# Transformer layer: causal self-attention, cross-attention and top-2 mixture of experts

A Trainium2 kernel in raw Bass, and a series of changes to it. Each change is traced through the code, then its result is given.

The kernel processes four batches of 256 tokens through layer norm, rotary self-attention, cross-attention and an expert feed-forward stage. `plan` produces one list `steps`, and the sync, GpSimd, VectorE, ScalarE and TensorE blocks each walk that list and emit their own part of each step that has one for them. Queries and keys are split into three BF16 parts, stacked by DMA into `stackQ` and `stackK`, and multiplied into PSUM banks of `psA` and `psB`; small products share the two banks of `psM`. Everything is ordered by hand-placed semaphores: pairs such as `a_full`/`a_taken` and `misc_full`/`misc_taken` hand banks over, `parts_*` count split parts, and `q_in`/`k_in` count DMA transfers in sixteens.

## The inputs

The reference program's inputs, by name, type and shape:

~~~text
x: float32 [4, 256, 128]
ctx_1024: float32 [4, 256, 128]
L0_attn_Wq: float32 [128, 128]
L0_attn_Wk: float32 [128, 128]
L0_attn_Wv: float32 [128, 128]
L0_attn_Wo: float32 [128, 128]
L0_xattn_W_kv: float32 [128, 256]
L0_xattn_W_q: float32 [128, 128]
L0_xattn_W_proj: float32 [128, 128]
L0_xattn_b_proj: float32 [128]
L0_ffn_gate_w: float32 [128, 8]
L0_ffn_w1: float32 [8, 128, 512]
L0_ffn_b1: float32 [8, 512]
L0_ffn_w2: float32 [8, 512, 128]
L0_ffn_b2: float32 [8, 128]
~~~

## The kernel

This version passes the check below. Parts that the changes do not touch are left out, as marked.

~~~python
from contextlib import ExitStack
import concourse.bass as bass
from concourse import mybir
ALU = mybir.AluOpType
ACT = mybir.ActivationFunctionType
AX_X = mybir.AxisListType.X
F32 = mybir.dt.float32
BF16 = mybir.dt.bfloat16
U32 = mybir.dt.uint32
NB, S, D = 4, 256, 128
P = 128
NT = S // P
NH, HD = 16, 8
NG, GH = 4, 4
NE, TOPK, FF = 8, 2, 512
NC = FF // P
NPART = 3
BLOCK = NPART * HD
ROWS = NPART * BLOCK
NFILL = NPART * NPART
MAXROW = ROWS
VW = 32
VC = HD + 1
SCALE = float(HD) ** -0.5
EPS = 1e-5
NHID = 4
UP_EARLY = 8
WARM = 16
MASKED = -2.0 ** 100
FFN_STEPS = ((-11, "u0"), (-10, "u1"), (-9, "u2"), (-8, "u3"), (-4, "u4"), (-3, "u5"), (-2, "u6"), (-1, "u7"),
             (1, "g0 g1"), (2, "d0 g2 d1"), (3, "d2 g3"), (4, "g4 g5 d3 d4"), (5, "s0 g6 g7 d5"), (6, "u8 d6"),
             (8, "d7 u9 d8"), (9, "s1 u10 d9 u11 d10 d11 s2"),
             (10, "u12 u13 d12 u14 d13 u15 d14 d15 s3"))
LAG = 11
NJOB = 2 * NB
GRP_UNITS = (3, 4)
def plan():
    extra = {}
    def put(half, *step):
        extra.setdefault(half, []).append(step)
    start = [("ln_stats", 0, 0), ("ln_apply", 0, 0), ("ln_turn", 0, 0), ("ln_stats", 0, 1), ("ln_apply", 0, 1),
             ("ln_stats", 0, 2), ("ln_stats", 0, 3), ("constants", 0, 0), ("qk_self", 0, 0), ("ln_turn", 0, 1),
             ("qk_cast", 0, 0), ("qk_self", 0, 1), ("ln_apply", 0, 2), ("ln_apply", 0, 3), ("stack_fill", 0, 0),
             ("stack_fill", 0, 1), ("keep_warm", 0, 0)]
    put(0, "ln_turn", 0, 2)
    put(1, "ln_turn", 0, 3)
    put(1, "qk_self", 0, 2)
    put(2, "ctx_turn", 1, 0)
    put(2, "v_self", 0, 0)
    put(3, "k_cross", 1, 0)
    put(3, "ctx_turn", 1, 1)
    put(4, "k_cross", 1, 1)
    put(4, "v_cross", 1, 0)
    put(5, "qk_self", 0, 3)
    put(5, "v_cross", 1, 1)
    put(6, "ctx_turn", 1, 2)
    put(7, "k_cross", 1, 2)
    put(7, "ctx_turn", 1, 3)
    put(8, "k_cross", 1, 3)
    put(9, "v_cross", 1, 2)
    put(10, "v_cross", 1, 3)
    for b, half in ((2, 7), (3, 12)):
        put(half, "stack_write", 0, b)
        put(half + 1, "stack_read", 0, b)
    for b in range(NB):
        put(16 + 3 * b, "k_split", 1, b)
        put(17 + 3 * b, "stack_write_k", 1, b)
    for b in range(1, NB):
        put(8 * b + 1, "v_self", 0, b)
    for j in range(NJOB):
        s, b = divmod(j, NB)
        n = 2 * NG * j
        put(n + 2 * NG, "max_rows", s, b)
        m = n + LAG + 10
        put(m, "o_turn", s, b)
        put(m + 1, "o_back", s, b)
        put(m + 2, "o_proj", s, b)
        put(m + 2, "ln_stats", s + 1, b)
        put(m + 3, "ln_apply", s + 1, b)
        put(m + 4, "ln_turn", s + 1, b)
        if s == 0:
            put(m, "stack_read_k", 1, b)
# ... lines 83 to 135 left out
def a_units_until(job):
    return sum(NG * GRP_UNITS[j // NB] for j in range(job + 1))
def b_units_until(group):
    return sum(GRP_UNITS[n // (NG * NB)] for n in range(group + 1))
def build(nc, x, ctx_in, w_self, w_cross, b_proj, rope, gate_w, w1_biases, w2, out):
    steps, a_total, b_total = plan()
    use = {(st["kind"], st["s"], st["b"]): st["misc"] for st in steps if st["misc"]}
    scratch = nc.dram_tensor("scratch", [2, NB, 2, NPART, P, S], BF16).ap()
    with ExitStack() as ctx:
        def sb(name, shape, dt=F32):
            return ctx.enter_context(nc.sbuf_tensor(name, shape, dt))
        def sem(name):
            return ctx.enter_context(nc.semaphore(name))
        def sems(name, n=NB):
            return [sem(f"{name}{i}") for i in range(n)]
# ... lines 151 to 180 left out
        V = sb("V", [P, 2, NB, NT, NH, VC])
        negmax = sb("negmax", [P, NB, NH, NT])
        maxT = sb("maxT", [NT * NH, NB, 2, P], BF16)
        E = sb("E", [P, 3, GH, NT, S])
# ... lines 185 to 192 left out
        NW = 6
        w1s = sb("w1s", [P, NW, FF + NC])
        w2s = sb("w2s", [P, NW, NC, D])
        psA = ctx.enter_context(nc.psum_tensor("psA", [P, 2, 512], F32))
        psB = ctx.enter_context(nc.psum_tensor("psB", [P, 2, 512], F32))
        psV = ctx.enter_context(nc.psum_tensor("psV", [P, 2, 512], F32))
        psM = ctx.enter_context(nc.psum_tensor("psM", [P, 2, 512], F32))
        def up_bank(q):
            if q < UP_EARLY:
                return psA[:, q % 2]
            return (psA[:, 0], psA[:, 1], psB[:, 0], psB[:, 1])[(q - UP_EARLY) % 4]
        def sum_bank(b):
            return psV[:, b % 2]
        x_in, ctx_loaded = sems("x_in"), sem("ctx_loaded")
        wQK_in, wVO_in, wC_in, rope_in = sem("wQK_in"), sem("wVO_in"), sem("wC_in"), sem("rope_in")
        gate_in, bproj_in = sem("gate_in"), sem("bproj_in")
        ident_set, consts, v_init, v_zeroed = sem("ident_set"), sem("consts"), sem("v_init"), sem("v_zeroed")
        ones16_set, ones_in = sem("ones16_set"), sem("ones_in")
        misc_full, misc_taken = sems("misc_full", 2), sems("misc_taken", 2)
        var_ready, rstd_ready, xn_ready = sem("var_ready"), sem("rstd_ready"), sem("xn_ready")
        parts_k_self, parts_q_self = sems("parts_k_self"), sems("parts_q_self")
        scr_k_self, scr_q_self = sems("scr_k_self"), sems("scr_q_self")
        parts_k, parts_q, scr_k = sems("parts_k"), sems("parts_q"), sems("scr_k")
        rope_first, qk_full = sem("rope_first"), sem("qk_full")
        first_sum, first_rest = sem("first_sum"), sem("first_rest")
        q_in, k_in, maxrow_in = sems("q_in"), sems("k_in"), sems("maxrow_in")
        a_full, a_taken = sem("a_full"), sem("a_taken")
        b_full, b_taken = sem("b_full"), sem("b_taken")
        v_full, v_taken = sem("v_full"), sem("v_taken")
        probs_ready = sem("probs_ready")
        seqrep, bias_added = sem("seqrep"), sem("bias_added")
        chosen, weights_ready = sem("chosen"), sem("weights_ready")
        b2_in, bias2_added = sems("b2_in"), sem("bias2_added")
        w1_in, w2_in, w2_scaled = sems("w1_in", NW), sems("w2_in", NW), sem("w2_scaled")
        up_full, gelu_done, down_done = sem("up_full"), sem("gelu_done"), sem("down_done")
        up_taken, y_taken = sem("up_taken"), sem("y_taken")
        stored = sem("stored")
        dve_own, pool_own = sem("dve_own"), sem("pool_own")
        block = ctx.enter_context(nc.Block())
        @block.sync
        def _(sp):
            for b in range(NB):
                sp.dma_start(res[:, b], x[b].rearrange("(t p) d -> p t d", p=P)).then_inc(x_in[b], 16)
                if b == 0:
                    sp.dma_start(wQK[:, :, :], w_self[:, 0:2, :]).then_inc(wQK_in, 16)
                    sp.dma_start(rope_sb[:, :, :], rope).then_inc(rope_in, 16)
            sp.dma_start(ctx_tok[:, :, :, :],
                         ctx_in.rearrange("b (t p) d -> p (b t) d", p=P)).then_inc(ctx_loaded, 16)
# ... lines 241 to 243 left out
            sp.dma_start(bproj[:, :], b_proj.partition_broadcast(P)).then_inc(bproj_in, 16)
            def write_parts(s, b, which, src, done):
                sp.dma_start(scratch[s, b, which].rearrange("i p t -> p i t"), src).then_inc(done, 16)
            def read_q(s, b):
                src = scratch[s, b, 0]
                thrice = bass.AP(src.tensor, src.offset, [[NH * S, NPART * HD], [0, NPART], [1, NH * S]])
                sp.dma_start(stackQ[0:ROWS, b], thrice).then_inc(q_in[b], 16)
            def fill_k(b, i, r, ready):
                sp.wait_ge(ready, r + 1)
                sp.dma_start(stackK[i * BLOCK + r:(i + 1) * BLOCK:NPART, b], parts[:, b, 1, r]).then_inc(k_in[b], 16)
            def fill_q(b, i, r, ready):
                sp.wait_ge(ready, i + 1)
                sp.dma_start(stackQ[i * BLOCK + r:(i + 1) * BLOCK:NPART, b], parts[:, b, 0, i]).then_inc(q_in[b], 16)
            def read_k(s, b):
                src = scratch[s, b, 1]
                by_part = bass.AP(src.tensor, src.offset, [[NH * S, HD], [P * S, NPART], [1, NH * S]])
                for i in range(NPART):
                    r = i * NPART * HD
                    sp.dma_start(stackK[r:r + NPART * HD, b], by_part).then_inc(k_in[b], 16)
            sp.wait_ge(ones16_set, 1)
            for i in range(2):
                half = ones16[i * P // 2:(i + 1) * P // 2, :]
                sp.dma_start(stackK[MAXROW + i:MAXROW + i + 1].rearrange("o b h t -> o (b h) t"),
                             half).then_inc(ones_in, 16)
            for st in steps:
                kind, s, b = st["kind"], st["s"], st["b"]
# ... lines 270 to 277 left out
                if kind == "stack_write" and s == 0:
                    sp.wait_ge(parts_k_self[b], NPART)
                    write_parts(0, b, 1, parts[:, b, 1], scr_k_self[b])
                    sp.wait_ge(parts_q_self[b], NPART)
                    write_parts(0, b, 0, parts[:, b, 0], scr_q_self[b])
                if kind == "stack_read" and s == 0:
# ... lines 284 to 287 left out
                if kind == "stack_write_k":
                    sp.wait_ge(parts_k[b], NPART)
                    write_parts(s, b, 1, parts_ctx[:, b], scr_k[b])
                if kind == "stack_read_k":
# ... lines 292 to 294 left out
                if kind == "max_rows":
                    sp.wait_ge(misc_taken[st["misc"][0][0]], st["misc"][0][1])
                    for i in range(2):
                        sp.dma_start(stackQ[MAXROW + i:MAXROW + i + 1, b].rearrange("o h (t q) -> o (h t) q", t=NT),
# ... lines 299 to 322 left out
        def _(pool):
            own = [0]
            def then(ins):
                own[0] += 1
                ins.then_inc(pool_own, 1)
                pool.wait_ge(pool_own, own[0])
            def split(src, dst, ready):
                pool.tensor_copy(dst[:, 0], src).then_inc(ready, 1)
                pool.wait_ge(ready, 1)
                then(pool.tensor_tensor(src, src, dst[:, 0], ALU.subtract))
                pool.tensor_copy(dst[:, 1], src).then_inc(ready, 1)
                pool.wait_ge(ready, 2)
                pool.tensor_tensor(dst[:, 2], src, dst[:, 1], ALU.subtract).then_inc(ready, 1)
            def constants():
                pool.memset(euler[:, :], 2.718281828459045).then_inc(consts, 1)
                then(pool.memset(ident16[:, :], 0.0))
                pool.affine_select(out=ident16[:, :], in_=ident16[:, :], compare_op=ALU.not_equal, fill=1.0, base=0,
                                   pattern=[[-1, P]], channel_multiplier=1).then_inc(consts, 1)
                for m, sign in ((mask16, 1), (mask16T, -1)):
                    then(pool.memset(m[:, :, :], 0.0))
                    pool.affine_select(out=m[:, :, :], in_=m[:, :, :], compare_op=ALU.is_ge, fill=MASKED, base=0,
                                       pattern=[[0, GH], [-sign, P]], channel_multiplier=sign).then_inc(consts, 1)
            then(pool.memset(neg_half[:, :], -0.5))
            then(pool.memset(ident[:, :], 0.0))
# ... lines 347 to 349 left out
            pool.memset(V[:, :, :, :, :, HD:VC].rearrange("p w b t h o -> p (w b t) (h o)"), 1.0).then_inc(v_init, 1)
            pool.memset(ones[:, :], 1.0).then_inc(consts, 1)
            def rsqrt_var(n, b):
                pool.wait_ge(var_ready, n + 1)
                then(pool.tensor_scalar(rstd[:, b, :], mv[:, b, :, 1], EPS, None, ALU.add))
                pool.tensor_tensor(rstd[:, b, :], rstd[:, b, :], neg_half[:, :], ALU.pow).then_inc(rstd_ready, 1)
                pool.wait_ge(rstd_ready, n + 1)
            for st in steps:
                kind, s, b, g, misc = st["kind"], st["s"], st["b"], st["g"], st["misc"]
                if kind == "ln_stats":
                    rsqrt_var(st["norm"], b)
                if kind == "constants":
                    constants()
                if kind == "qk_self" and b >= 2:
                    for bank, k in misc:
                        pool.wait_ge(misc_taken[bank], k)
                    for w, ready in ((1, parts_k_self[b]), (0, parts_q_self[b])):
                        cs, sn = rot[:, b % 2, 0, w], rot[:, b % 2, 1, w]
                        then(pool.tensor_tensor(cs, cs, sn, ALU.add))
                        split(cs, parts[:, b, w], ready)
                if kind == "q_cross":
                    if b == 0:
                        pool.wait_ge(bproj_in, 16)
                    pool.wait_ge(xn_ready, NB + b + 1)
                    pool.tensor_tensor(res[:, b], res[:, b],
                                       bproj[:, :].rearrange("p (o d) -> p o d", o=1).to_broadcast([P, NT, D]),
                                       ALU.add).then_inc(bias_added, 1)
                if kind == "k_split":
                    for bank, k in use[("k_cross", s, b)]:
                        pool.wait_ge(misc_taken[bank], k)
                    split(kc[:, b], parts_ctx[:, b], parts_k[b])
                if kind == "route":
                    bank, k = misc[0]
                    pool.wait_ge(misc_taken[bank], k)
                    pool.tensor_tensor(small[:, b, 1, 0:1], euler[:, 0:1], small[:, b, 0, 0:1],
                                       ALU.pow).then_inc(probs_ready, 1)
                if kind == "moe_up" and s == 0 and g == 0:
                    pool.wait_ge(weights_ready, b + 1)
                    pool.wait_ge(b2_in[b], 16 * TOPK)
                    for k in range(TOPK):
                        then(pool.tensor_scalar(b2all[:, k], b2all[:, k], small[:, b, 6, k:k + 1], None, ALU.mult))
                    then(pool.tensor_tensor(b2all[:, 0], b2all[:, 0], b2all[:, 1], ALU.add))
                    both = b2all[:, 0:1, :].to_broadcast([P, NT, D])
                    pool.tensor_tensor(res[:, b], res[:, b], both, ALU.add).then_inc(bias2_added, 1)
        @block.vector
        def _(dve):
            own = [0]
            def then(ins):
                own[0] += 1
                ins.then_inc(dve_own, 1)
                dve.wait_ge(dve_own, own[0])
            def split(src, dst, ready):
                dve.tensor_copy(dst[:, 0], src).then_inc(ready, 1)
                dve.wait_ge(ready, 1)
                then(dve.tensor_tensor(src, src, dst[:, 0], ALU.subtract))
                dve.tensor_copy(dst[:, 1], src).then_inc(ready, 1)
                dve.wait_ge(ready, 2)
                dve.tensor_tensor(dst[:, 2], src, dst[:, 1], ALU.subtract).then_inc(ready, 1)
            def rope_terms(bank, out, sem_done):
                h = P // 2
                raw = bank.rearrange("p (w t) -> p w t", w=2)
                cos = rope_sb[:, 0:1, :].to_broadcast([P, 2, S])
                dve.tensor_tensor(out[:, 0], raw, cos, ALU.mult)
                dve.tensor_tensor(out[0:h, 1], raw[h:P], rope_sb[0:h, 1:2, :].to_broadcast([h, 2, S]), ALU.mult)
                dve.tensor_tensor(out[h:P, 1], raw[0:h], rope_sb[h:P, 1:2, :].to_broadcast([h, 2, S]),
                                  ALU.mult).then_inc(sem_done, 1)
            dve.memset(psV[:, :, :], 0.0).then_inc(v_zeroed, 1)
            for st in steps:
                kind, s, b, g, misc, unit = st["kind"], st["s"], st["b"], st["g"], st["misc"], st["unit"]
                job = s * NB + b
                if kind == "ln_stats":
# ... lines 421 to 427 left out
                        last = dve.bn_aggr(mv[:, b, t, :], stats[:, b, t, :])
                    last.then_inc(var_ready, 1)
                if kind == "ln_apply":
                    dve.wait_ge(rstd_ready, st["norm"] + 1)
                    for t in range(NT):
                        last = dve.tensor_scalar(xn[:, b, t, :], res[:, b, t, :], mv[:, b, t, 0:1], rstd[:, b, t:t + 1],
                                                 ALU.subtract, ALU.mult)
                    last.then_inc(xn_ready, 1)
                if kind == "qk_self":
                    if b < 2:
                        if b == 0:
                            dve.wait_ge(rope_in, 16)
                        dve.wait_ge(qk_full, b + 1)
                        rope_terms(psB[:, b], rot[:, b], rope_first)
                        dve.wait_ge(rope_first, b + 1)
                        if b == 0:
                            both = ((1, parts_k_self[b]), (0, parts_q_self[b]))
                            for w, ready in both:
                                dve.tensor_tensor(rot[:, b, 0, w], rot[:, b, 0, w], rot[:, b, 1, w],
                                                  ALU.add).then_inc(first_sum, 1)
                            for n, (w, ready) in enumerate(both):
                                dve.wait_ge(first_sum, n + 1)
                                dve.wait_ge(ready, 1)
                                dve.tensor_tensor(rot[:, b, 0, w], rot[:, b, 0, w], parts[:, b, w, 0],
                                                  ALU.subtract).then_inc(first_rest, 1)
                            for n, (w, ready) in enumerate(both):
                                dve.wait_ge(first_rest, n + 1)
                                dve.wait_ge(ready, 2)
                                dve.tensor_tensor(parts[:, b, w, 2], rot[:, b, 0, w], parts[:, b, w, 1],
                                                  ALU.subtract).then_inc(ready, 1)
                            continue
                        for w, ready in ((1, parts_k_self[b]), (0, parts_q_self[b])):
                            cs = rot[:, b, 0, w]
                            then(dve.tensor_tensor(cs, cs, rot[:, b, 1, w], ALU.add))
                            split(cs, parts[:, b, w], ready)
                    else:
                        bank, k = misc[0]
                        dve.wait_ge(misc_full[bank], k)
                        dve.wait_ge(parts_q_self[b - 2], NPART)
                        rope_terms(psM[:, bank], rot[:, b % 2], misc_taken[bank])
                if kind == "q_cross":
                    bank, k = misc[0]
                    dve.wait_ge(misc_full[bank], k)
                    qq, dst = rot[:, b % 2, 0, 0], parts[:, b, 0]
                    dve.tensor_copy(dst[:, 0], psM[:, bank, 0:S]).then_inc(parts_q[b], 1)
                    dve.wait_ge(parts_q[b], 1)
                    dve.tensor_tensor(qq, psM[:, bank, 0:S], dst[:, 0], ALU.subtract).then_inc(misc_taken[bank], 1)
                    dve.wait_ge(misc_taken[bank], k)
                    dve.tensor_copy(dst[:, 1], qq).then_inc(parts_q[b], 1)
                    dve.wait_ge(parts_q[b], 2)
                    dve.tensor_tensor(dst[:, 2], qq, dst[:, 1], ALU.subtract).then_inc(parts_q[b], 1)
                if kind == "scores_max":
                    u, bank = st["u"], unit % 2
                    dve.wait_ge(a_full, unit + 1)
                    if s == 0 and u == 0:
                        h, nh, t = g * GH, GH, 0
# ... lines 484 to 487 left out
                    dve.tensor_reduce(negmax[:, b, h:h + nh, t], psA[:, bank].rearrange("p (h k) -> p h k", h=nh),
                                      AX_X, ALU.max, negate=True).then_inc(a_taken, 1)
                if kind == "max_rows":
                    bank, k = misc[0]
# ... lines 492 to 495 left out
                    then(dve.tensor_copy(maxT[:, b, 0, :], m))
                    dve.tensor_tensor(maxT[:, b, 1, :], m, maxT[:, b, 0, :], ALU.subtract).then_inc(misc_taken[bank], 1)
                if kind == "o_turn":
                    for t, (bank, k) in enumerate(misc):
# ... lines 500 to 503 left out
                        dve.tensor_tensor(oN[:, job % 2, t, :].rearrange("p (h c) -> p h c", c=HD), o[:, :, 0:HD], r,
                                          ALU.mult).then_inc(misc_taken[bank], 1)
                if kind == "o_proj":
                    bank, k = misc[0]
# ... lines 508 to 510 left out
                    y = psM[:, bank, 0:S].rearrange("p (t d) -> p t d", t=NT)
                    dve.tensor_tensor(res[:, b], res[:, b], y, ALU.add).then_inc(misc_taken[bank], 1)
                    dve.wait_ge(misc_taken[bank], k)
                if kind == "route_mean":
                    turned = use[("ln_turn", 2, b)][0]
                    dve.wait_ge(misc_taken[turned[0]], turned[1])
                    dve.tensor_scalar(xn[:, b, 0, :], ones[:, :], seqsum[:, b, 0:1], 1.0 / S, ALU.mult,
                                      ALU.mult).then_inc(seqrep, 1)
                if kind == "route":
# ... lines 520 to 523 left out
                    dve.max_index(top_i[:, b, :], v[:, 4], psM[:, bank, 0:NE]).then_inc(chosen, 1)
                    dve.tensor_tensor(v[:, 0, 0:1], v[:, 4, 1:2], v[:, 4, 0:1], ALU.subtract).then_inc(misc_taken[bank], 1)
                if kind == "route_pick":
                    v = small[:, b]
# ... lines 528 to 537 left out
                if kind == "moe_up" and 2 * (b * TOPK + s) + g < UP_EARLY:
                    n = b * TOPK + s
                    q = 2 * n + g
                    if q == 0:
                        for i in range(NB):
                            dve.wait_ge(q_in[i], (16 * NFILL if i < 2 else 16) + 16 * NFILL)
                    dve.wait_ge(up_full, q + 1)
                    dve.tensor_copy(hid[:, n % NHID, 2 * g:2 * g + 2, :],
                                    up_bank(q).rearrange("p (c t) -> p c t", c=2)).then_inc(up_taken, 1)
                if kind == "moe_out":
                    dve.wait_ge(down_done, 2 * TOPK * (b + 1))
                    dve.wait_ge(bias2_added, b + 1)
                    dve.tensor_tensor(res[:, b], res[:, b], sum_bank(b)[:, 0:S].rearrange("p (t d) -> p t d", t=NT),
                                      ALU.add).then_inc(y_taken, 1)
        @block.scalar
        def _(act):
            for st in steps:
                kind, s, b, g, misc, unit = st["kind"], st["s"], st["b"], st["g"], st["misc"], st["unit"]
                job = s * NB + b
                if kind == "ln_turn":
                    bank, k = misc[0]
                    act.wait_ge(misc_full[bank], k)
                    if s < 2:
                        act.activation(xnT[:, b, :], psM[:, bank, 0:S], ACT.Copy).then_inc(misc_taken[bank], 1)
                    else:
                        act.activation(xnT[:, b, :], psM[:, bank, 0:S], ACT.Copy,
                                       accum_out=seqsum[:, b, 0:1]).then_inc(misc_taken[bank], 1)
                if kind == "qk_cast":
                    for n, done in enumerate((first_sum, first_rest)):
                        for m, (w, ready) in enumerate(((1, parts_k_self[b]), (0, parts_q_self[b]))):
                            act.wait_ge(done, m + 1)
                            act.activation(parts[:, b, w, n], rot[:, b, 0, w], ACT.Copy).then_inc(ready, 1)
                if kind == "stack_fill" and s == 0 and b == 0:
                    for i in range(NPART):
                        for r in range(NPART):
                            act.wait_ge(parts_q_self[b], i + 1)
                            act.dma_start(stackQ[i * BLOCK + r:(i + 1) * BLOCK:NPART, b],
                                          parts[:, b, 0, i]).then_inc(q_in[b], 16)
                if kind == "ctx_turn":
                    bank, k = misc[0]
                    act.wait_ge(misc_full[bank], k)
                    act.activation(ctxT[:, b, :], psM[:, bank, 0:S], ACT.Copy).then_inc(misc_taken[bank], 1)
                if kind in ("v_self", "v_cross"):
                    bank, k = misc[0]
                    act.wait_ge(misc_full[bank], k)
                    act.activation(V[:, s, b, :, :, 0:HD],
                                   psM[:, bank, 0:S].rearrange("p (t h d) -> p t h d", t=NT, h=NH),
                                   ACT.Copy).then_inc(misc_taken[bank], 1)
                if kind == "k_cross":
                    bank, k = misc[0]
                    act.wait_ge(misc_full[bank], k)
                    act.activation(kc[:, b], psM[:, bank, 0:S], ACT.Copy).then_inc(misc_taken[bank], 1)
                if kind == "scores_exp":
                    grp = job * NG + g
                    u, bank = st["u"], unit % 2
                    if grp >= 3 and u == 0:
                        act.wait_ge(v_full, grp - 2)
                    act.wait_ge(b_full, unit + 1)
                    if s == 0 and u < 2:
                        dst = E[:, grp % 3, 2 * u:2 * u + 2, 0, :]
# ... lines 598 to 603 left out
                if kind == "values" and st["u"] == 1:
                    grp = job * NG + g
                    act.wait_ge(v_full, grp + 1)
                    if g == 0 and job >= 2:
                        for bank, k in use[("o_turn", *divmod(job - 2, NB))]:
                            act.wait_ge(misc_full[bank], k)
                    act.activation(oT[:, job % 2, g, :], psV[:, grp % 2, 0:S], ACT.Copy).then_inc(v_taken, 1)
                if kind == "o_back":
                    bank, k = misc[0]
                    act.wait_ge(misc_full[bank], k)
                    act.activation(oNT[:, job % 2, :], psM[:, bank, 0:S], ACT.Copy).then_inc(misc_taken[bank], 1)
                if kind in ("moe_up", "moe_gelu"):
                    n = b * TOPK + s
                    q = 2 * n + g
                    h = hid[:, n % NHID]
                    act.wait_ge(w1_in[n % NW], 16 * (n // NW + 1))
                    if kind == "moe_gelu":
                        act.wait_ge(up_taken, q + 1)
                    elif q >= UP_EARLY:
                        act.wait_ge(up_full, q + 1)
                        act.wait_ge(down_done, q - 2 * NHID + 1)
                    for c in range(2):
                        if kind == "moe_up" and q < UP_EARLY:
# ... lines 627 to 631 left out
        def _(pe):
            def misc_free(bank, k):
                if k > 1:
                    pe.wait_ge(misc_taken[bank], k - 1)
            def taken(kind, s, b):
                for bank, k in use[(kind, s, b)]:
                    pe.wait_ge(misc_taken[bank], k)
            def turn(src, bank):
                for t in range(NT):
                    last = pe.transpose(psM[:, bank, t * P:(t + 1) * P], src[:, t, :], ident[:, :])
                return last
            for st in steps:
# ... lines 644 to 661 left out
                if kind == "v_self":
# ... lines 663 to 667 left out
                    last.then_inc(misc_full[bank], 1)
                if kind == "ctx_turn":
                    if b == 0:
                        pe.wait_ge(ctx_loaded, 16)
                    turn(ctx_tok[:, b], bank).then_inc(misc_full[bank], 1)
                if kind == "k_cross":
                    if b == 0:
                        pe.wait_ge(wC_in, 16)
                    taken("ctx_turn", 1, b)
                    pe.matmul(psM[:, bank, 0:S], wC[:, 1, :], ctxT[:, b, :], start=True,
                              stop=True).then_inc(misc_full[bank], 1)
                if kind == "v_cross":
                    for t in range(NT):
                        last = pe.matmul(psM[:, bank, t * P:(t + 1) * P], ctxT[:, b, t * P:(t + 1) * P], wC[:, 2, :],
                                         start=True, stop=True)
                    last.then_inc(misc_full[bank], 1)
                if kind == "q_cross":
                    taken("ln_turn", 1, b)
                    pe.matmul(psM[:, bank, 0:S], wC[:, 0, :], xnT[:, b, :], start=True,
                              stop=True).then_inc(misc_full[bank], 1)
                if kind == "keep_warm":
                    pe.wait_ge(consts, 5)
                    pe.wait_ge(parts_q_self[b], NPART)
                    for _ in range(WARM):
                        pe.matmul(psA[:, 0], ident16[:, :], mask16[:, :, :].rearrange("p h k -> p (h k)"), start=True,
                                  stop=True)
                if kind == "scores_max":
                    u, bank = st["u"], unit % 2
                    if g == 0 and u == 0:
                        own_fills = 16 * NFILL if b < 2 else 16
                        pe.wait_ge(q_in[b], own_fills + 16 * NFILL * s)
                        own_fills = 16 * NFILL if b < 2 else 16 * NPART
                        pe.wait_ge(k_in[b], own_fills + 16 * NPART * s)
                    if unit >= 2:
                        pe.wait_ge(a_taken, unit - 1)
                    if s == 0 and u == 0:
                        heads, t, keys = range(g * GH, (g + 1) * GH), 0, P
                    elif s == 0:
                        heads, t, keys = range(g * GH + 2 * (u - 1), g * GH + 2 * u), 1, S
                    else:
                        heads, t, keys = range(g * GH + 2 * (u % 2), g * GH + 2 * (u % 2) + 2), u // 2, S
                    for i, h in enumerate(heads):
                        last = pe.matmul(psA[:, bank, i * keys:(i + 1) * keys], stackQ[0:ROWS, b, h, t * P:(t + 1) * P],
                                         stackK[0:ROWS, b, h, 0:keys], start=(s == 1 or i == 0), stop=(s == 1),
                                         skip_group_check=True)
                    if s == 0:
                        blocks = psA[:, bank].rearrange("p (h k) -> p h k", h=len(heads))[:, :, keys - P:keys]
                        last = pe.matmul(blocks, ident16[:, :], mask16[:, 0:len(heads), :], start=False, stop=True,
                                         skip_group_check=True)
# ... lines 717 to 720 left out
                if kind == "scores_exp":
# ... lines 722 to 724 left out
                    if unit >= 2:
                        pe.wait_ge(b_taken, unit - 1)
                    if s == 0 and u < 2:
                        heads, t, q0 = range(g * GH + 2 * u, g * GH + 2 * u + 2), 0, 0
# ... lines 729 to 780 left out
                if kind == "route":
# ... lines 782 to 784 left out
                    pe.matmul(psM[:, bank, 0:NE], xn[:, b, 0, :], gate_sb[:, :], start=True,
                              stop=True).then_inc(misc_full[bank], 1)
                if kind == "moe_up":
                    n = b * TOPK + s
# ... lines 789 to 823 left out
def kernel(x, ctx_1024, L0_attn_Wq, L0_attn_Wk, L0_attn_Wv, L0_attn_Wo, L0_xattn_W_kv, L0_xattn_W_q,
# ... lines 825 to 851 left out
    args = [nc.dram_tensor(k, v.shape, mybir.dt.from_np(v.dtype), kind="ExternalInput").ap() for k, v in arrays.items()]
    out = nc.dram_tensor("out_dram", (NB, S, D), F32, kind="ExternalOutput").ap()
# ... lines 854 to 857 left out
~~~

## The check

Each version is built for the chip and then run in the instruction-level simulator with its race detector on. The run must end, and the outputs must be finite and agree with the reference within bounds. A version can fail by a data race (a PSUM bank conflict among them), a semaphore race, a deadlock, NaN or inf, wrong values, a read of memory that it has not written, or a refusal by the build. The simulator fills memory that was never written with NaN and refuses most reads of bytes that still belong to an earlier tile.

## Change 1, to the kernel above

~~~diff
--- before.py
+++ after.py
@@ -374,9 +374,9 @@
                     pool.tensor_tensor(res[:, b], res[:, b],
                                        bproj[:, :].rearrange("p (o d) -> p o d", o=1).to_broadcast([P, NT, D]),
                                        ALU.add).then_inc(bias_added, 1)
-                if kind == "k_split":
-                    for bank, k in use[("k_cross", s, b)]:
-                        pool.wait_ge(misc_taken[bank], k)
+                if kind == "k_cross":
+                    bank, k = misc[0]
+                    pool.wait_ge(misc_taken[bank], k)
                     split(kc[:, b], parts_ctx[:, b], parts_k[b])
                 if kind == "route":
                     bank, k = misc[0]
~~~

The change moves the GpSimd split of `kc[:, b]` into `parts_ctx[:, b]` from the `k_split` step to the earlier `k_cross` step, with the wait now read from that step's own `misc`. Two things are to be checked: whether the `misc_taken[bank]` wait covers ScalarE's write of `kc[:, b]`, and whether GpSimd's new order of waits leaves every engine able to advance.

`use` stores `st["misc"]` under `(kind, s, b)`, so `use[("k_cross", s, b)]` and the `misc` of the `k_cross` step hold the same pair. ScalarE's `act.activation(kc[:, b], psM[:, bank, 0:S], ACT.Copy)` carries the increment of `misc_taken[bank]` itself, and `misc_free` makes use `k` of a bank wait for `k - 1`. Count `k` therefore comes from this activation, and GpSimd rewrites `kc[:, b]` in place only after it.

All engines walk `steps` in one order. GpSimd now stops at halves 3, 4, 7 and 8. The awaited chain is a `ctx_turn` listed one half earlier, then the TensorE matmul and the ScalarE copy of the same step; its other gates are the DMA counts `ctx_loaded` and `wC_in` and the bank's earlier use, emptied by ScalarE or VectorE. GpSimd signals none of these. Its `qk_self` split for batch 2 is listed at half 1, and the one for batch 3, at half 5, feeds `stack_write` at half 12. `kc[:, b]` and `parts_ctx[:, b]` are separate per batch, and `stack_write_k` still awaits `parts_k[b]` at 3. The new wait depends on no later GpSimd step, so every engine advances.

Verdict: it passes the check.

Result: the version passed the check.

## Change 2, to the kernel above

~~~diff
--- before.py
+++ after.py
@@ -25,8 +25,9 @@
 EPS = 1e-5
 NHID = 4
 UP_EARLY = 8
-WARM = 16
+WARM = 10
 MASKED = -2.0 ** 100
+LARGEST = 2.0 ** 126
 FFN_STEPS = ((-11, "u0"), (-10, "u1"), (-9, "u2"), (-8, "u3"), (-4, "u4"), (-3, "u5"), (-2, "u6"), (-1, "u7"),
              (1, "g0 g1"), (2, "d0 g2 d1"), (3, "d2 g3"), (4, "g4 g5 d3 d4"), (5, "s0 g6 g7 d5"), (6, "u8 d6"),
              (8, "d7 u9 d8"), (9, "s1 u10 d9 u11 d10 d11 s2"),
@@ -38,30 +39,32 @@
     extra = {}
     def put(half, *step):
         extra.setdefault(half, []).append(step)
-    start = [("ln_stats", 0, 0), ("ln_apply", 0, 0), ("ln_turn", 0, 0), ("ln_stats", 0, 1), ("ln_apply", 0, 1),
-             ("ln_stats", 0, 2), ("ln_stats", 0, 3), ("constants", 0, 0), ("qk_self", 0, 0), ("ln_turn", 0, 1),
-             ("qk_cast", 0, 0), ("qk_self", 0, 1), ("ln_apply", 0, 2), ("ln_apply", 0, 3), ("stack_fill", 0, 0),
-             ("stack_fill", 0, 1), ("keep_warm", 0, 0)]
+    start = [("ln_stats", 0, 0), ("constants", 0, 0), ("ln_apply", 0, 0), ("ln_turn", 0, 0), ("ln_stats", 0, 1),
+             ("constants", 0, 1), ("ln_apply", 0, 1), ("ln_stats", 0, 2), ("ln_stats", 0, 3), ("qk_self", 0, 0),
+             ("ln_turn", 0, 1), ("qk_cast", 0, 0), ("qk_self", 0, 1), ("stack_put", 0, 0), ("ctx_turn", 1, 0),
+             ("ctx_turn", 1, 1), ("keep_warm", 0, 0), ("stack_fill", 0, 0), ("stack_get", 0, 0), ("k_cross", 1, 0),
+             ("v_cross", 1, 0), ("keep_warm", 0, 1), ("stack_put", 0, 1), ("stack_fill", 0, 1), ("stack_get", 0, 1),
+             ("ln_apply", 0, 2)]
     put(0, "ln_turn", 0, 2)
-    put(1, "ln_turn", 0, 3)
-    put(1, "qk_self", 0, 2)
-    put(2, "ctx_turn", 1, 0)
-    put(2, "v_self", 0, 0)
-    put(3, "k_cross", 1, 0)
-    put(3, "ctx_turn", 1, 1)
+    put(1, "ln_apply", 0, 3)
+    put(1, "v_self", 0, 0)
+    put(2, "qk_self", 0, 2)
+    put(3, "rope", 0, 2)
+    put(3, "ln_turn", 0, 3)
     put(4, "k_cross", 1, 1)
-    put(4, "v_cross", 1, 0)
     put(5, "qk_self", 0, 3)
-    put(5, "v_cross", 1, 1)
-    put(6, "ctx_turn", 1, 2)
-    put(7, "k_cross", 1, 2)
-    put(7, "ctx_turn", 1, 3)
-    put(8, "k_cross", 1, 3)
-    put(9, "v_cross", 1, 2)
-    put(10, "v_cross", 1, 3)
-    for b, half in ((2, 7), (3, 12)):
-        put(half, "stack_write", 0, b)
-        put(half + 1, "stack_read", 0, b)
+    put(6, "v_cross", 1, 1)
+    put(7, "ctx_turn", 1, 2)
+    put(7, "max_rows", 0, 0)
+    put(8, "rope", 0, 3)
+    put(9, "k_cross", 1, 2)
+    put(9, "ctx_turn", 1, 3)
+    put(10, "v_cross", 1, 2)
+    put(12, "k_cross", 1, 3)
+    put(13, "v_cross", 1, 3)
+    put(9, "stack_write", 0, 2)
+    put(10, "stack_read", 0, 2)
+    put(14, "stack_write", 0, 3)
     for b in range(NB):
         put(16 + 3 * b, "k_split", 1, b)
         put(17 + 3 * b, "stack_write_k", 1, b)
~~~

The change reorders the steps in `plan`, adds step names such as `stack_put`, `stack_get` and `rope`, repeats some steps, lowers `WARM` and defines `LARGEST`. Two things are to be checked: whether the listed steps bring `q_in[3]` and `k_in[3]` to the counts that TensorE awaits, and whether `ident16` and `mask16` stay unwritten once `consts` has released their readers.

The old loop `for b, half in ((2, 7), (3, 12))` gave batches 2 and 3 a `stack_write` and a `stack_read` each. The new list gives batch 3 only `put(14, "stack_write", 0, 3)`. TensorE's first unit of that batch awaits `q_in[3]` at 16 and `k_in[3]` at 48, the amounts that one `read_q` and the three transfers of `read_k` add. This is a second fault, but it belongs to job 3, well after the start list.

`consts` gets 1 from `pool.memset(ones[:, :], 1.0)` and 4 from each call of `constants()`. The start list now holds `("constants", 0, 0)` and `("constants", 0, 1)`: the first call reaches 5, and the second zeroes and refills `ident16` and `mask16`.

`keep_warm` awaits `consts` at 5 and `parts_q_self[0]` at 3. The latter comes through VectorE, whose newest GpSimd signal by then is `rstd_ready` from `ln_stats` of batch 1, listed before `("constants", 0, 1)`. Nothing orders the second `affine_select` into `mask16` against the warm-up matmuls that read it, which is a data race.

Verdict: it fails with a data race.

Result: the version failed with a data race.

~~~text
RaceCondition: Single-core race (core 0)
READ(mask16) without proper synchronization with prior op WRITE(mask16) which is Pool instruction #27, but this READ is only synchronized with Pool instructions through #22.
Prior Instruction I-517 :  PL TensorScalarAffineSelect out=[dt.bfloat16@mask16_set:[[512, 128], [1, 512]]] in=[R[Pool_val_-243269632_518], dt.bfloat16@mask16_set:[[512, 128], [1, 512]]] base=0 pattern=[[0, 4], [-1, 128]] channel_multiplier=1 compare_op=AluOpType.is_ge fill_value=nan  update:S[consts]++1
Current Instruction I-1880 :  PE Matmult wait:S[parts_q_self0]>=3 out=[dt.float32@psA_set:[[1024, 128], [1, 512]]] in=[dt.bfloat16@mask16_set:[[512, 128], [1, 512]], dt.bfloat16@ident16_set:[[128, 128], [1, 128]]] start_tensor_calc=True stop_tensor_calc=True tile_size=(128, 128) tile_position=(0, 0) 
~~~

## Change 3, to the kernel above

~~~diff
--- before.py
+++ after.py
@@ -25,7 +25,7 @@
 EPS = 1e-5
 NHID = 4
 UP_EARLY = 8
-WARM = 16
+WARM = 12
 MASKED = -2.0 ** 100
 FFN_STEPS = ((-11, "u0"), (-10, "u1"), (-9, "u2"), (-8, "u3"), (-4, "u4"), (-3, "u5"), (-2, "u6"), (-1, "u7"),
              (1, "g0 g1"), (2, "d0 g2 d1"), (3, "d2 g3"), (4, "g4 g5 d3 d4"), (5, "s0 g6 g7 d5"), (6, "u8 d6"),
@@ -687,10 +687,11 @@
                               stop=True).then_inc(misc_full[bank], 1)
                 if kind == "keep_warm":
                     pe.wait_ge(consts, 5)
-                    pe.wait_ge(parts_q_self[b], NPART)
-                    for _ in range(WARM):
-                        pe.matmul(psA[:, 0], ident16[:, :], mask16[:, :, :].rearrange("p h k -> p (h k)"), start=True,
-                                  stop=True)
+                    for gate, count, repeats in ((parts_q_self[0], NPART, WARM), (q_in[0], 16 * 5, WARM // 2)):
+                        pe.wait_ge(gate, count)
+                        for _ in range(repeats):
+                            pe.matmul(psA[:, 0], ident16[:, :], mask16[:, :, :].rearrange("p h k -> p (h k)"),
+                                      start=True, stop=True)
                 if kind == "scores_max":
                     u, bank = st["u"], unit % 2
                     if g == 0 and u == 0:
~~~

The change lowers `WARM` to 12 and makes `keep_warm` issue a second run of `WARM // 2` matmuls after a wait for `q_in[0]` at `16 * 5`. Two things are to be checked: whether `psA[:, 0]` carries nothing from either run into the first `scores_max` unit, and whether `16 * 5` is a well-defined count on `q_in[0]` while the `stack_fill` transfers increment it.

Each warm-up matmul writes all 512 columns of `psA[:, 0]` with `start=True`. Unit 0 of `scores_max` uses the same bank: four heads of 128 columns, the first with `start=(s == 1 or i == 0)` true. That start clears the written bits over the bank, so heads 1 to 3 overwrite, and matmuls complete in program order. Neither run leaves anything behind.

ScalarE's `stack_fill` issues nine transfers, each with `.then_inc(q_in[b], 16)`, 144 in all. Their only waits are for `parts_q_self[0]` at 1, 2 and 3, and `keep_warm` has already awaited 3, so all nine may be in flight at the new wait. The Trainium skill, in "DMA: Bandwidth & Descriptors", states that completion is not FIFO per issuing engine and that an intermediate count does not tell which bytes have landed.

Five of the nine make 80, and no line fixes which five. The matmuls behind the wait read only `ident16` and `mask16`, and unit 0 awaits 144, so a chip would lose nothing; the ambiguous wait is still a semaphore race.

Verdict: it fails with a semaphore race.

Result: the version failed with a semaphore race.

~~~text
SemaphoreRace: PE (I-1869) waits for semaphore $156 q_in0 >= 80, which can be met by Activation (I-1344) (incremented it to 16), Activation (I-1346) (incremented it to 32), Activation (I-1348) (incremented it to 48), Activation (I-1350) (incremented it to 64), Activation (I-1352) (incremented it to 80) and also by Activation (I-1348) (incremented it to 48), Activation (I-1350) (incremented it to 64), Activation (I-1352) (incremented it to 80), Activation (I-1354) (incremented it to 96), Activation (I-1356) (incremented it to 112): on hardware the wait may pass after either.
~~~

## Change 4, on top of change 1

~~~diff
--- before.py
+++ after.py
@@ -25,7 +25,6 @@
 EPS = 1e-5
 NHID = 4
 UP_EARLY = 8
-WARM = 16
 MASKED = -2.0 ** 100
 FFN_STEPS = ((-11, "u0"), (-10, "u1"), (-9, "u2"), (-8, "u3"), (-4, "u4"), (-3, "u5"), (-2, "u6"), (-1, "u7"),
              (1, "g0 g1"), (2, "d0 g2 d1"), (3, "d2 g3"), (4, "g4 g5 d3 d4"), (5, "s0 g6 g7 d5"), (6, "u8 d6"),
@@ -214,7 +213,6 @@
         scr_k_self, scr_q_self = sems("scr_k_self"), sems("scr_q_self")
         parts_k, parts_q, scr_k = sems("parts_k"), sems("parts_q"), sems("scr_k")
         rope_first, qk_full = sem("rope_first"), sem("qk_full")
-        first_sum, first_rest = sem("first_sum"), sem("first_rest")
         q_in, k_in, maxrow_in = sems("q_in"), sems("k_in"), sems("maxrow_in")
         a_full, a_taken = sem("a_full"), sem("a_taken")
         b_full, b_taken = sem("b_full"), sem("b_taken")
@@ -440,22 +438,6 @@
                         dve.wait_ge(qk_full, b + 1)
                         rope_terms(psB[:, b], rot[:, b], rope_first)
                         dve.wait_ge(rope_first, b + 1)
-                        if b == 0:
-                            both = ((1, parts_k_self[b]), (0, parts_q_self[b]))
-                            for w, ready in both:
-                                dve.tensor_tensor(rot[:, b, 0, w], rot[:, b, 0, w], rot[:, b, 1, w],
-                                                  ALU.add).then_inc(first_sum, 1)
-                            for n, (w, ready) in enumerate(both):
-                                dve.wait_ge(first_sum, n + 1)
-                                dve.wait_ge(ready, 1)
-                                dve.tensor_tensor(rot[:, b, 0, w], rot[:, b, 0, w], parts[:, b, w, 0],
-                                                  ALU.subtract).then_inc(first_rest, 1)
-                            for n, (w, ready) in enumerate(both):
-                                dve.wait_ge(first_rest, n + 1)
-                                dve.wait_ge(ready, 2)
-                                dve.tensor_tensor(parts[:, b, w, 2], rot[:, b, 0, w], parts[:, b, w, 1],
-                                                  ALU.subtract).then_inc(ready, 1)
-                            continue
                         for w, ready in ((1, parts_k_self[b]), (0, parts_q_self[b])):
                             cs = rot[:, b, 0, w]
                             then(dve.tensor_tensor(cs, cs, rot[:, b, 1, w], ALU.add))
@@ -562,11 +544,6 @@
                     else:
                         act.activation(xnT[:, b, :], psM[:, bank, 0:S], ACT.Copy,
                                        accum_out=seqsum[:, b, 0:1]).then_inc(misc_taken[bank], 1)
-                if kind == "qk_cast":
-                    for n, done in enumerate((first_sum, first_rest)):
-                        for m, (w, ready) in enumerate(((1, parts_k_self[b]), (0, parts_q_self[b]))):
-                            act.wait_ge(done, m + 1)
-                            act.activation(parts[:, b, w, n], rot[:, b, 0, w], ACT.Copy).then_inc(ready, 1)
                 if kind == "stack_fill" and s == 0 and b == 0:
                     for i in range(NPART):
                         for r in range(NPART):
@@ -685,14 +662,10 @@
                     taken("ln_turn", 1, b)
                     pe.matmul(psM[:, bank, 0:S], wC[:, 0, :], xnT[:, b, :], start=True,
                               stop=True).then_inc(misc_full[bank], 1)
-                if kind == "keep_warm":
-                    pe.wait_ge(consts, 5)
-                    pe.wait_ge(parts_q_self[b], NPART)
-                    for _ in range(WARM):
-                        pe.matmul(psA[:, 0], ident16[:, :], mask16[:, :, :].rearrange("p h k -> p (h k)"), start=True,
-                                  stop=True)
                 if kind == "scores_max":
                     u, bank = st["u"], unit % 2
+                    if unit == 0:
+                        pe.wait_ge(consts, 5)
                     if g == 0 and u == 0:
                         own_fills = 16 * NFILL if b < 2 else 16
                         pe.wait_ge(q_in[b], own_fills + 16 * NFILL * s)
~~~

The change deletes `WARM`, the `keep_warm` and `qk_cast` handlers and the special path for batch 0, which now uses `split` on VectorE, and moves the `consts` wait to the first `scores_max` unit. Two things are to be checked: whether each count of `parts_k_self[0]` and `parts_q_self[0]` follows its part's write, and whether the moved wait precedes every TensorE read of the constants.

With the special path gone, batch 0 reaches the loop that calls `split(cs, parts[:, b, w], ready)` on VectorE. There the copy into `dst[:, 0]` gives count 1, the copy into `dst[:, 1]` count 2 and the subtraction into `dst[:, 2]` count 3, each increment carried by the writing instruction and the first two awaited before the next stage. GpSimd's `qk_self` split is limited to `b >= 2` and ScalarE's `qk_cast` is deleted, so VectorE alone supplies these counts. `stack_fill` reads part `i` after `i + 1`, and `fill_k` reads part `r` after `r + 1`. The increments of `first_sum` and `first_rest` leave together with the waits on them.

`consts` receives 1 from `ones` and 4 from `constants()`: `euler`, `ident16`, `mask16`, `mask16T`. A wait for 5 therefore covers all of them. With the warm-up deleted, TensorE's printed reads of `ident16` and `mask16` stand in `scores_max`, and `if unit == 0:` puts the wait ahead of that unit's matmuls. GpSimd's `constants` follows only `ln_stats` steps, which wait on VectorE's `var_ready`, so no circle through TensorE forms.

Verdict: it passes the check.

Result: the version passed the check.

## Change 5, to the kernel above

~~~diff
--- before.py
+++ after.py
@@ -687,10 +687,11 @@
                               stop=True).then_inc(misc_full[bank], 1)
                 if kind == "keep_warm":
                     pe.wait_ge(consts, 5)
-                    pe.wait_ge(parts_q_self[b], NPART)
-                    for _ in range(WARM):
-                        pe.matmul(psA[:, 0], ident16[:, :], mask16[:, :, :].rearrange("p h k -> p (h k)"), start=True,
-                                  stop=True)
+                    for gate, count, repeats in ((parts_q_self[0], NPART, WARM), (q_in[0], 16 * 5, WARM // 2)):
+                        pe.wait_ge(gate, count)
+                        for _ in range(repeats):
+                            pe.matmul(psA[:, 0], ident16[:, :], mask16[:, :, :].rearrange("p h k -> p (h k)"),
+                                      start=True, stop=True)
                 if kind == "scores_max":
                     u, bank = st["u"], unit % 2
                     if g == 0 and u == 0:
~~~

The change keeps `WARM` at 16 and gives `keep_warm` a second run of `WARM // 2` matmuls, issued after TensorE waits for `q_in[0]` to reach `16 * 5`. Two things are to be checked: whether that wait names a value that the concurrent `stack_fill` transfers on `q_in[0]` reach in a determined order, and whether those transfers can be issued without any work that TensorE performs after `keep_warm`.

In `stack_fill`, ScalarE issues `NPART` times `NPART`, nine, transfers into `stackQ`, and every one adds 16 to the single semaphore `q_in[0]`, 144 in all. Three wait for `parts_q_self[0]` at 1, three at 2 and three at 3; none waits for another's completion. TensorE has passed `parts_q_self[0]` at 3 when it meets the wait for `16 * 5`, so all nine may be outstanding. By the Trainium skill, "DMA: Bandwidth & Descriptors", a later transfer on one issuing queue may finish before an earlier one, and transfers sharing a semaphore fill each other's counts. The first five can supply 80, and so can a set that leaves out the first; no printed line selects one set.

The gates of those transfers are counts from `qk_self` and `qk_cast`. TensorE's share, `ln_turn` of batches 0 and 1 and `qk_self` of batch 0, is listed before `keep_warm`, so issuing needs nothing after it and no circle forms.

The second run reads only `ident16` and `mask16`, and unit 0 awaits 144, so a chip would compute the same scores. The check nevertheless meets a wait with several possible suppliers, a semaphore race.

Verdict: it fails with a semaphore race.

Result: the version failed with a semaphore race.

~~~text
SemaphoreRace: PE (I-1873) waits for semaphore $156 q_in0 >= 80, which can be met by Activation (I-1344) (incremented it to 16), Activation (I-1346) (incremented it to 32), Activation (I-1348) (incremented it to 48), Activation (I-1350) (incremented it to 64), Activation (I-1352) (incremented it to 80) and also by Activation (I-1348) (incremented it to 48), Activation (I-1350) (incremented it to 64), Activation (I-1352) (incremented it to 80), Activation (I-1354) (incremented it to 96), Activation (I-1356) (incremented it to 112): on hardware the wait may pass after either.
~~~
